# A change to a kernel

A Trainium2 kernel in raw Bass. Each change is traced through the code before it is run; then its result is given, and at the end why.

## The inputs

From the reference program:

~~~python
kernel_name = 'mk_macaron_d1_jaxref_r8_591c04'
~~~

The reference program's inputs, by name, type and shape:

~~~text
L0_attn_x: float32 [4, 512, 128]
L0_attn_Wa: float32 [128, 16]
L0_attn_ba: float32 [16]
L0_attn_We: float32 [128, 16]
L0_attn_be: float32 [16]
L0_attn_Wi: float32 [128, 128]
L0_attn_Wo: float32 [128, 128]
L0_attn_Wv: float32 [128, 128]
L0_attn_Wout: float32 [128, 128]
L0_attn_chi: float32 [16]
L0_attn_beta_p: float32 [16]
L0_attn_iv_p: float32 [16]
L0_attn_ov_p: float32 [16]
L0_ffn_gate_w: float32 [128, 8]
L0_ffn_Wg: float32 [8, 128, 256]
L0_ffn_Wu: float32 [8, 128, 256]
L0_ffn_Wd: float32 [8, 256, 128]
~~~

## The kernel

This version passes the check below. Parts that the changes do not touch are left out, as marked.

~~~python
import math
from contextlib import ExitStack
import concourse.bass as bass
from concourse import mybir
P = 128
F32 = mybir.dt.float32
F32R = mybir.dt.float32r
F16 = mybir.dt.float16
BF16 = mybir.dt.bfloat16
U32 = mybir.dt.uint32
I32 = mybir.dt.int32
ALU = mybir.AluOpType
ACT = mybir.ActivationFunctionType
AX = mybir.AxisListType
LOWEST = -3.0e38
LN_EPS = 1e-5
SUM_EPS = 1e-8
class Steps:
    def __init__(self, eng, sem, turn=0, per=0):
        self.eng, self.sem, self.before, self.n, self.per = eng, sem, turn * per, 0, per
    def did(self, ins):
        self.n += 1
        ins.then_inc(self.sem, 1)
    def settle(self):
        self.eng.wait_ge(self.sem, self.before + self.n)
    def end_turn(self):
        assert self.n == self.per, (self.n, self.per)
def macaron_block(nc, x_in, Wa, ba, We, be, Wi, Wo, Wv, Wout, chi, beta_p, iv_p, ov_p, gate_w, Wg, Wu, Wd, out):
    B, S, D = x_in.shape
    H = Wa.shape[1]
    DH = D // H
    E, _, I = Wg.shape
    K = max(1, int(S / E * 2))
    C = S // P
    CL = C // 2
    T = B * C
    BE = B * E
    MI = I // P
    G = 4
    HG = H // G
    PAIRS = HG // 2
    VW = 32
    SCORE_SCALE = 1.0 / math.sqrt(DH)
    assert D == P and K == P and S == 512 and DH == 8 and H == 16 and MI == 2 and E == 8 and BE == 32
    with ExitStack() as ctx:
        def sb(name, shape, dt=F32):
            return ctx.enter_context(nc.sbuf_tensor(name, shape, dt))
        def sem(name):
            return ctx.enter_context(nc.semaphore(name))
# ... lines 50 to 53 left out
        earlier = sb("earlier", [P, P], F16)
# ... lines 55 to 91 left out
        slot = sb("slot", [P, C, BE], F16)
# ... lines 93 to 108 left out
        q_stack = sb("q_stack", [P, G, PAIRS, S], F32R)
        k_stack = sb("k_stack", [P, G, HG, S], F32R)
        v_ext = sb("v_ext", [P, G, C, HG, VW])
        neg_max = sb("neg_max", [P, G, C, HG])
        max_rows = sb("max_rows", [HG, 2, S], F32R)
# ... lines 114 to 125 left out
        wy_lo = part_hi[:].rearrange("p u q (b d) -> p u (q b) d", d=D)[:, :, B:2 * B]
        place = q_stack[:].rearrange("p (u b) q s -> p u (b q) s", u=2)
        moeT = combined[:].rearrange("p (b c) d -> p b (c d)", b=B)
        w_rot = sb("w_rot", [P, D])
        hp = sb("hp", [P, 16])
        row_i = sb("row_i", [P, 2], I32)
        parts_dram = nc.dram_tensor("parts_dram", [2, B, H, DH, 4, S], F32, kind="Internal").ap()
        zero_rows_dram = nc.dram_tensor("zero_rows_dram", [PAIRS, S], F32, kind="Internal").ap()
        ps = ctx.enter_context(nc.psum_tensor("ps", [P, 8, 512], F32))
# ... lines 135 to 143 left out
        def by(n, name):
            return [sem(f"{name}{i}") for i in range(n)]
        dve_norm, var_ready, std_ready = by(3, "dve_norm"), by(3, "var_ready"), by(3, "std_ready")
        xn_ready, xn_turned, xnT_ready = by(3, "xn_ready"), by(3, "xn_turned"), by(3, "xnT_ready")
        pool_halves, halves_ready = by(2, "pool_halves"), by(2, "halves_ready")
        logits_ready, dve_route, shifted_ready = by(2, "logits_ready"), by(2, "dve_route"), by(2, "shifted_ready")
# ... lines 150 to 167 left out
        qk_projected, qk_hi_ready, qk_lo_ready = sem("qk_projected"), sem("qk_hi_ready"), sem("qk_lo_ready")
        hi_stored, lo_stored = ([by(2, f"{name}_stored{u}_") for u in range(2)] for name in ("hi", "lo"))
        vae_projected, vae_ready = sem("vae_projected"), sem("vae_ready")
        gate_exp_ready, gate_one_ready, gates_ready = sem("gate_exp_ready"), sem("gate_one_ready"), sem("gates_ready")
        swap_ready, wout_swapped, dve_rot, act_rot, rot_ready = (
            sem("swap_ready"), sem("wout_swapped"), sem("dve_rot"), sem("act_rot"), sem("rot_ready"))
        stacks_loaded, max_rows_loaded = by(G, "stacks_loaded"), by(G, "max_rows_loaded")
        max_scores_ready = sem("max_scores_ready")
        max_taken = sem("max_taken")
        max_turned, max_rows_ready = sem("max_turned"), sem("max_rows_ready")
        scores_ready = sem("scores_ready")
        probs_ready = sem("probs_ready")
        probs_used = sem("probs_used")
        values_ready = sem("values_ready")
        heads_copied = sem("heads_copied")
        heads_turned = sem("heads_turned")
        dve_heads = sem("dve_heads")
        heads_normed = sem("heads_normed")
        combined_turned, combinedT_ready = sem("combined_turned"), sem("combinedT_ready")
        attention_out, x_attended = sem("attention_out"), sem("x_attended")
        head_starts = [(hidden_ready[l], MI) for l in range(2)] + [(weighted_ready[l], 1) for l in range(2)] + [
            (scatter_done[l], 2) for l in range(2)] + [
            (max_taken, 2), (scores_ready, 1), (probs_ready, 2), (probs_used, 2), (heads_copied, 1),
            (heads_turned, 2), (heads_normed, 1)]
        MAX_UNITS = HG * C
        EXP_UNITS = HG * 2
        TURN_BANK, OUT_BANK = (0, 0, 0, 4), (1, 1, 1, 5)
        NORM_AT = 13
        def after(i, o, per, more=0):
            return i * (2 * per) + (per * o + more)
        block = ctx.enter_context(nc.Block())
        @block.sync
        def _(sp):
            for b in range(B):
                sp.dma_start(x[:, b * C:(b + 1) * C, :], x_in[b].rearrange("(c p) d -> p c d", p=P)).then_inc(x_loaded[b], 16)
            sp.dma_start(gate_sb[:], gate_w).then_inc(gate_loaded, 16)
            def load_expert(l, e, u):
                sp.dma_start(wg_sb[:, u:u + 1, :], Wg.rearrange("e d i -> d e i")[:, bass.ds(e, 1), :]).then_inc(expert_loaded[l][u], 16)
                sp.dma_start(wu_sb[:, u:u + 1, :], Wu.rearrange("e d i -> d e i")[:, bass.ds(e, 1), :]).then_inc(expert_loaded[l][u], 16)
                sp.dma_start(wd_sb[:, u:u + 1], Wd.rearrange("e (m p) d -> p e m d", p=P)[:, bass.ds(e, 1)]).then_inc(expert_loaded[l][u], 16)
            load_expert(0, 0, 0)
            load_expert(0, 1, 1)
            for dst, src in ((wi_sb[:], Wi), (wo_sb[:], Wo), (wvae_sb[:, 0:D], Wv), (wvae_sb[:, D:D + H], Wa),
                             (wvae_sb[:, D + H:], We), (wout_sb[:], Wout),
                             (bias_row[:, D:D + H], ba.rearrange("(a h) -> a h", a=1).broadcast_to([P, H])),
# ... lines 213 to 217 left out
            def load_experts(l):
                with sp.Fori(1, E // 2) as i:
                    for u in range(2):
                        sp.wait_ge(down_done[l], 2 * i + (u - 1))
                        load_expert(l, 2 * i + u, u)
            load_experts(0)
            sp.wait_ge(consts_made, 7)
            sp.dma_start(zero_rows_dram, zeros[0:PAIRS].bitcast(F32).rearrange("p (a t) -> p a t", a=1).broadcast_to([PAIRS, 2, S // 2])).then_inc(zero_rows_stored, 16)
            def store_parts(b):
                for qk in range(2):
                    blocks = parts_dram[qk, b].rearrange("h d (m n) t -> m n (h d) t", m=2)
                    for half, (parts, ready, stored) in enumerate(((part_hi, qk_hi_ready, hi_stored), (part_lo, qk_lo_ready, lo_stored))):
                        sp.wait_ge(ready, 2 * b + qk + 1)
                        twice = blocks[half] if qk == 0 else blocks[:, half]
                        sp.dma_start(twice.rearrange("n r t -> r n t"),
                                     parts[:, b % 2, qk, :].bitcast(F32).unsqueeze(1).broadcast_to([P, 2, S])).then_inc(stored[b % 2][qk], 16)
            def load_stacks(b, g):
                for qk in range(2):
                    rows = parts_dram[qk].rearrange("b (g pp jj) d a t -> g jj b (d a) pp t", g=G, pp=PAIRS)
                    for jj in range(2):
                        at = slice(64 * jj, 64 * jj + 4 * DH)
                        stack = q_stack[at, g] if qk == 0 else k_stack[at, g].rearrange("r (pp jj) t -> r jj pp t", jj=2)[:, jj]
                        sp.dma_start(stack.bitcast(F32), rows[g, jj, bass.ds(b, 1)].squeeze(0)).then_inc(stacks_loaded[g], 16)
            def clear_max_rows(g):
                for jj in range(2):
                    sp.dma_start(q_stack[64 * jj + 4 * DH:64 * jj + 4 * DH + 1, g].bitcast(F32), zero_rows_dram).then_inc(stacks_loaded[g], 16)
            def load_max_rows(n, g):
                sp.wait_ge(max_rows_ready, n + 1)
                for jj in range(2):
                    sp.dma_start(q_stack[64 * jj + 32:64 * jj + 33, g].bitcast(F32),
                                 max_rows[2 * jj:2 * jj + 2, g % 2, :].bitcast(F32)).then_inc(max_rows_loaded[g], 16)
            sp.wait_ge(scattered[0], B)
            sp.wait_ge(zero_rows_stored, 16)
            sp.wait_ge(attention_consts, 3)
            for g in range(G):
                clear_max_rows(g)
            store_parts(0)
            store_parts(1)
            for g in range(G):
                for qk in range(2):
                    sp.wait_ge(hi_stored[0][qk], 16)
                    sp.wait_ge(lo_stored[0][qk], 16)
                load_stacks(0, g)
                if g < 2:
                    store_parts(2 + g)
            load_max_rows(0, 0)
            for u in range(2):
                for qk in range(2):
                    sp.wait_ge(hi_stored[u][qk], 16 * B // 2)
                    sp.wait_ge(lo_stored[u][qk], 16 * B // 2)
            load_max_rows(1, 1)
            with sp.Fori(0, B - 1) as b:
                for step in range(1, G + 1):
                    n = b * G + step
                    sp.wait_ge(scores_ready, n * EXP_UNITS + 1)
                    clear_max_rows((step + 3) % G)
                    load_stacks(b + 1, (step + 3) % G)
                    load_max_rows(n + 1, (step + 1) % G)
            for step in range(1, G - 1):
                load_max_rows((B - 1) * G + step + 1, step + 1)
            sp.wait_ge(down_done[0], E)
            load_expert(1, 0, 0)
            load_expert(1, 1, 1)
            load_experts(1)
            for b in range(B):
                sp.wait_ge(x_added[1], b + 1)
                sp.dma_start(out[b].rearrange("(c p) d -> p c d", p=P), x[:, b * C:(b + 1) * C, :]).then_inc(out_stored, 16)
            sp.wait_ge(out_stored, 16 * B)
        @block.gpsimd
        def _(pool):
# ... lines 288 to 307 left out
            def attention_constants():
                nc.gpsimd.memset(bias_row[:, 0:D], 0.0).then_inc(pool_consts, 1)
                nc.gpsimd.memset(v_ext[:], 0.0).then_inc(pool_consts, 1)
                nc.gpsimd.memset(k_stack[:].bitcast(F32), 0.0).then_inc(pool_consts, 1)
                pool.wait_ge(pool_consts, 5)
                nc.gpsimd.memset(v_ext[:, :, :, :, DH + 1:DH + 2], 1.0).then_inc(attention_consts, 1)
                for jj in range(2):
                    pool.wait_ge(attention_consts, 1 + jj)
                    ones_rows = k_stack[64 * jj + 4 * DH:64 * jj + 4 * DH + 1].rearrange("r g (pp jj) t -> r g jj pp t", jj=2)[:, :, jj]
                    nc.gpsimd.memset(ones_rows.bitcast(F32), 1.0).then_inc(attention_consts, 1)
            def halves(l):
                for b in range(B):
                    t = slice(b * C, (b + 1) * C)
                    pool.wait_ge(xn_ready[2 * l], C * (b + 1))
                    nc.gpsimd.tensor_copy(xn_hi[:, t], xn[:, t]).then_inc(pool_halves[l], 1)
                    pool.wait_ge(pool_halves[l], b + 1)
                    nc.gpsimd.tensor_tensor(xn_lo[:, t], xn[:, t], xn_hi[:, t], ALU.subtract).then_inc(halves_ready[l], 1)
# ... lines 325 to 347 left out
            def extend_values(b):
                for g in range(G):
                    if not isinstance(b, int):
                        pool.wait_ge(probs_used, b * (2 * G) + (2 * (g - G) + 4))
                    heads = slice(g * HG, (g + 1) * HG)
                    ex = expression[:, bass.ds(b * C, C), heads].unsqueeze(3)
                    v = vae[:, bass.ds(b * C, C), g * HG * DH:(g + 1) * HG * DH].rearrange("p c (j d) -> p c j d", d=DH)
                    nc.gpsimd.tensor_tensor(v_ext[:, g, :, :, 0:DH], v, ex.broadcast_to([P, C, HG, DH]), ALU.mult).then_inc(values_ready, 1)
                    nc.gpsimd.tensor_copy(v_ext[:, g, :, :, DH:DH + 1], ex).then_inc(values_ready, 1)
            extend_values(0)
# ... lines 358 to 362 left out
        def _(act):
            def root(n, b):
                t = slice(b * C, (b + 1) * C)
                act.wait_ge(var_ready[n], b + 1)
                nc.scalar.activation(std[:, t], mean_var[:, t, 1], ACT.Sqrt).then_inc(std_ready[n], 1)
            def copy_xnT(n, b):
                act.wait_ge(xn_turned[n], b + 1)
                nc.scalar.copy(xnT[:, b, :], ps[:, b, :]).then_inc(xnT_ready[n], 1)
            def rotation():
                act.wait_ge(attn_weights_loaded, 16 * 12)
                nc.scalar.activation(hp[:, 0:3], head_params[:, 0:3], ACT.Exp, scale=-1.0).then_inc(act_rot, 1)
                nc.scalar.activation(hp[:, 3:4], head_params[:, 3:4], ACT.Tanh).then_inc(act_rot, 1)
                act.wait_ge(rot_ready, 1)
                nc.scalar.activation(hp[:, 10:12], hp[:, 8:10], ACT.Sin).then_inc(act_rot, 1)
            def route(l):
                act.wait_ge(shifted_ready[l], 1)
                nc.scalar.activation(expo[:], shifted[:], ACT.Exp).then_inc(exp_ready[l], 1)
                if l == 0:
                    rotation()
                for n in range(2 * B):
                    b, first = n // 2, 4 * (n % 2)
                    act.wait_ge(gathered[l], b + 1)
                    nc.scalar.copy(picked[:, first:first + 4, b, :],
                                   ps[:, 4 + n % 4, :].rearrange("p (e s) -> p e s", e=4)).then_inc(picked_ready[l], 1)
            def experts(l):
                def silus(i, o):
                    for m in range(MI):
                        act.wait_ge(gate_up_done[l], after(i, o, 2 * MI, 2 * m + 1))
                        act.wait_ge(hidden_ready[l], after(i, o, MI, m + 1))
                        nc.scalar.activation(silu[:, m, :], ps[:, 4 + 2 * m, :], ACT.Silu).then_inc(silu_ready[l], 1)
                def copy_down(i, o):
                    act.wait_ge(down_done[l], after(i, o, 1, 1))
                    nc.scalar.copy(down_out[:], ps[:, 6, :]).then_inc(down_copied[l], 1)
                silus(0, 0)
                with act.Fori(0, E // 2 - 1) as i:
                    for o in (1, 2):
                        copy_down(i, o - 1)
                        silus(i, o)
                copy_down(0, E - 2)
                silus(0, E - 1)
                copy_down(0, E - 1)
                for b in range(B):
                    act.wait_ge(scattered[l], b + 1)
                    nc.scalar.mul(moeT[:, b, :], ps[:, b, :], 0.5).then_inc(moeT_ready[l], 1)
            root(0, 0)
            for b in range(B):
                if b < B - 1:
                    root(0, b + 1)
                copy_xnT(0, b)
            route(0)
            experts(0)
            def copy_qk_hi(b):
                for qk in range(2):
                    act.wait_ge(qk_projected, 2 * b + qk + 1)
                    if b >= 2:
                        act.wait_ge(hi_stored[b % 2][qk], 16 * (b // 2))
                    nc.scalar.copy(part_hi[:, b % 2, qk, :], ps[:, 4 + qk, :]).then_inc(qk_hi_ready, 1)
            root(1, 0)
            root(1, 1)
            copy_xnT(1, 0)
            root(1, 2)
            copy_qk_hi(0)
            copy_xnT(1, 1)
            root(1, 3)
            copy_xnT(1, 2)
            copy_qk_hi(1)
            copy_xnT(1, 3)
            copy_qk_hi(2)
            copy_qk_hi(3)
            act.wait_ge(vae_ready, T // 2)
            nc.scalar.activation(gate_exp, vae[:, :, D:], ACT.Exp, scale=-1.0).then_inc(gate_exp_ready, 1)
            def copy_max_rows(n, slot):
                act.wait_ge(max_turned, n + 1)
                nc.scalar.copy(max_rows[:, slot, :], ps[0:HG, 7, :]).then_inc(max_rows_ready, 1)
            copy_max_rows(0, 0)
            def copy_heads(n, slot):
                act.wait_ge(probs_used, n * 2 + 4)
                act.wait_ge(heads_turned, n + 1)
                nc.scalar.copy(heads_out[:, slot, :], ps[:, 6, :]).then_inc(heads_copied, 1)
            def attend(n, g, has_before, has_next):
                for k in range(EXP_UNITS):
                    banks = slice(2 + 2 * (k % 2), 4 + 2 * (k % 2))
                    act.wait_ge(scores_ready, n * EXP_UNITS + (k + 2))
                    act.wait_ge(probs_used, n * 2 + (k // 4 + 1))
                    nc.scalar.activation(probs[:, k].rearrange("p c s -> p (c s)"), ps[:, banks, :].rearrange("p c s -> p (c s)"),
                                         ACT.Exp, scale=SCORE_SCALE).then_inc(probs_ready, 1)
                    if k == 1 and has_next:
                        copy_max_rows(n + 1, (g + 1) % 2)
                    if k == 3 and has_before:
                        copy_heads(n - 1, (g - 1) % 2)
            attend(0, 0, False, True)
            with act.Fori(0, B - 1) as b:
                for step in range(1, G + 1):
                    attend(b * G + step, step % G, True, True)
# ... lines 457 to 469 left out
        def _(dve):
            def norm_stats(n, b, steps):
                tiles = range(b * C, (b + 1) * C)
                for t in tiles:
                    steps.did(nc.vector.bn_stats(out=stats[:, t, :], in_=x[:, t, :]))
                steps.settle()
                for t in tiles:
                    steps.did(nc.vector.bn_aggr(out=mean_var[:, t, :], in_=stats[:, t, :]))
                steps.settle()
                v = mean_var[:, b * C:(b + 1) * C, 1]
                nc.vector.tensor_scalar(v, v, LN_EPS, None, ALU.add).then_inc(var_ready[n], 1)
            def norm_apply(n, b, steps):
                t0 = slice(b * C, (b + 1) * C)
                dve.wait_ge(std_ready[n], b + 1)
                steps.did(nc.vector.reciprocal(rstd[:, t0], std[:, t0]))
                steps.settle()
                for t in range(b * C, (b + 1) * C):
                    nc.vector.tensor_scalar(xn[:, t, :], x[:, t, :], mean_var[:, t, 0:1], rstd[:, t:t + 1],
                                            ALU.subtract, ALU.mult).then_inc(xn_ready[n], 1)
            def rotation_angles(steps):
# ... lines 490 to 493 left out
                for s in range(2):
                    nc.vector.tensor_copy(swapped[:, :, s], straight[:, :, 1 - s]).then_inc(swap_ready, 1)
                steps.did(nc.vector.tensor_scalar(row_i[:, 1:2], row_i[:, 0:1], 4, None, ALU.bitwise_and))
                dve.wait_ge(act_rot, 2)
                steps.did(nc.vector.tensor_scalar(hp[:, 0:3], hp[:, 0:3], 1.0, None, ALU.add))
                steps.settle()
                steps.did(nc.vector.tensor_scalar(hp[:, 15:16], row_i[:, 1:2], -0.5, 1.0, ALU.mult, ALU.add))
# ... lines 501 to 506 left out
                steps.settle()
                nc.vector.tensor_scalar(hp[:, 9:10], hp[:, 7:8], math.pi / 2, None, ALU.add).then_inc(rot_ready, 1)
            def rotation_rows(steps):
                steps.did(nc.vector.tensor_tensor(hp[:, 12:13], hp[:, 5:6], hp[:, 6:7], ALU.mult))
# ... lines 511 to 523 left out
            def route(l):
# ... lines 525 to 577 left out
                steps.settle()
                nc.vector.scalar_tensor_tensor(out=slot[:], in0=slot_before[:], scalar=1.0, in1=taken[:],
                                               op0=ALU.add, op1=ALU.mult).then_inc(slot_ready[l], 1)
                dve.wait_ge(slot_ready[l], 1)
                for b in range(B):
                    for c in range(C):
                        nc.vector.tensor_tensor(pick[:, b, c], slot_row[:].unsqueeze(1).broadcast_to([P, E, K]),
                                                slot[:, c, b * E:(b + 1) * E].unsqueeze(2).broadcast_to([P, E, K]),
                                                ALU.is_equal).then_inc(pick_ready[l], 1)
                dve.wait_ge(facts_gathered[l], 1)
                facts_by_slot = ps[:, 1, 0:5 * BE].rearrange("p (r w) -> p r w", w=5)
                nc.vector.tensor_reduce(indexT[:].rearrange("p b e -> p (b e)"), facts_by_slot[:, :, 0:2], AX.X, ALU.add).then_inc(slot_facts_ready[l], 1)
                nc.vector.tensor_reduce(gateT[:].rearrange("p b e -> p (b e)"), facts_by_slot[:, :, 2:5], AX.X, ALU.add).then_inc(slot_facts_ready[l], 1)
            def experts(l):
                def make_place(i, o):
                    u = o % 2
                    dve.wait_ge(scatter_done[l], after(i, o, 1, 1))
                    for b in range(B):
                        nc.vector.tensor_scalar(place[:, u, b, :], token_row[:], indexT[:, b, bass.ds(2 * i + o, 1)], None,
                                                ALU.is_equal).then_inc(place_ready[l], 1)
                def gate_times_up(i, o):
                    u = o % 2
                    for m in range(MI):
                        dve.wait_ge(silu_ready[l], after(i, o, MI, m + 1))
                        dve.wait_ge(gate_up_done[l], after(i, o, 2 * MI, 2 * m + 2))
                        nc.vector.tensor_tensor(hidden[:, u, m, :], silu[:, m, :], ps[:, 5 - m, :], ALU.mult).then_inc(hidden_ready[l], 1)
                def weigh(i, o, before=True):
                    u = o % 2
                    dve.wait_ge(down_turned[l], after(i, o, 1, 1))
                    if before:
                        dve.wait_ge(scatter_ready[l], after(i, o, 2))
                    nc.vector.tensor_tensor(weighted[:], ps[:, 7, :].rearrange("p (b d) -> p b d", b=B),
                                            gateT[:, :, bass.ds(2 * i + o, 1)].broadcast_to([P, B, D]), ALU.mult).then_inc(weighted_ready[l], 1)
                    dve.wait_ge(weighted_ready[l], after(i, o, 1, 2))
                    dve.wait_ge(scatter_done[l], after(i, o, 1, 1))
                    nc.vector.tensor_copy(wy_hi[:, u], weighted[:]).then_inc(scatter_ready[l], 1)
                    dve.wait_ge(scatter_ready[l], after(i, o, 2, 1))
                    nc.vector.tensor_tensor(wy_lo[:, u], weighted[:], wy_hi[:, u].bitcast(F32), ALU.subtract).then_inc(scatter_ready[l], 1)
                gate_times_up(0, 0)
                dve.wait_ge(slot_facts_ready[l], 2)
                make_place(0, 0)
                gate_times_up(0, 1)
                weigh(0, 0, before=False)
                make_place(0, 1)
                with dve.Fori(0, E // 2 - 1) as i:
                    for o in (2, 3):
                        gate_times_up(i, o)
                        weigh(i, o - 1)
                        make_place(i, o)
                weigh(0, E - 1)
            def add_moe(l, b):
                dve.wait_ge(moe_turned[l], b + 1)
                xs = x[:, b * C:(b + 1) * C, :].rearrange("p c d -> p (c d)")
                nc.vector.tensor_tensor(xs, xs, ps[:, 4 + b, :], ALU.add).then_inc(x_added[l], 1)
            def take_max(n, g, u):
                col, qt = u // C, u % C
                dve.wait_ge(max_scores_ready, n * MAX_UNITS + (u + 1))
                nc.vector.tensor_reduce(neg_max[:, g, qt, col:col + 1], ps[:, u % 2, :], AX.X, ALU.max, negate=True).then_inc(max_taken, 1)
            def take_maxima(n):
                for u in range(MAX_UNITS):
                    take_max(n, n, u)
            steps = Steps(dve, dve_norm[0])
            for b in range(B):
                dve.wait_ge(x_loaded[b], 16)
                norm_stats(0, b, steps)
                if b > 0:
                    norm_apply(0, b - 1, steps)
            norm_apply(0, B - 1, steps)
            route(0)
            experts(0)
            def split_qk_lo(b):
                for qk in range(2):
                    dve.wait_ge(qk_hi_ready, 2 * b + qk + 1)
                    if b >= 2:
                        dve.wait_ge(lo_stored[b % 2][qk], 16 * (b // 2))
                    nc.vector.tensor_tensor(part_lo[:, b % 2, qk, :], ps[:, 4 + qk, :], part_hi[:, b % 2, qk, :].bitcast(F32),
                                            ALU.subtract).then_inc(qk_lo_ready, 1)
            def add_bias(b):
                for w in range(2):
                    n = 2 * b + w
                    dve.wait_ge(vae_projected, n + 1)
                    nc.vector.tensor_tensor(vae[:, 2 * n:2 * n + 2, :], ps[:, 6 + w, 0:2 * (D + 2 * H)].rearrange("p (t f) -> p t f", t=2),
                                            bias_row[:].unsqueeze(1).broadcast_to([P, 2, D + 2 * H]), ALU.add).then_inc(vae_ready, 1)
            steps = Steps(dve, dve_norm[1])
            for b in range(B):
                add_moe(0, b)
                dve.wait_ge(x_added[0], b + 1)
                norm_stats(1, b, steps)
                if b > 0:
                    norm_apply(1, b - 1, steps)
            split_qk_lo(0)
            norm_apply(1, B - 1, steps)
            dve.wait_ge(attention_consts, 3)
            add_bias(0)
            for b in range(1, B):
                split_qk_lo(b)
                add_bias(b)
            take_maxima(0)
            dve.wait_ge(gate_exp_ready, 1)
            nc.vector.tensor_scalar(gate_one, gate_exp, 1.0, None, ALU.add).then_inc(gate_one_ready, 1)
            dve.wait_ge(gate_one_ready, 1)
            nc.vector.reciprocal(expression[:], gate_one[:, :, H:]).then_inc(gates_ready, 1)
            nc.vector.tensor_scalar(z_weight[:], gate_one[:, :, 0:H], SUM_EPS, None, ALU.mult).then_inc(gates_ready, 1)
            dve.wait_ge(gates_ready, 2)
            def norm_heads(b, g, steps, between=lambda: None):
                n = b * G + g
                dve.wait_ge(heads_turned, n + 3)
                o = ps[:, 7, :].rearrange("p (c j w) -> p c j w", c=C, j=HG)
                zw = z_weight[:, bass.ds(b * C, C), g * HG:(g + 1) * HG]
                steps.did(nc.vector.tensor_tensor(den_a[:], o[:, :, :, DH + 1], zw, ALU.mult))
                between()
                steps.settle()
                steps.did(nc.vector.tensor_tensor(den_b[:], o[:, :, :, DH], den_a[:], ALU.add))
                between()
                steps.settle()
                steps.did(nc.vector.reciprocal(den_r[:], den_b[:]))
                between()
                steps.settle()
                dst = combined[:, bass.ds(b * C, C), g * HG * DH:(g + 1) * HG * DH].rearrange("p c (j d) -> p c j d", j=HG)
                nc.vector.tensor_tensor(dst, o[:, :, :, 0:DH], den_r[:].unsqueeze(3).broadcast_to([P, C, HG, DH]),
                                        ALU.mult).then_inc(heads_normed, 1)
            def attend(b, step, steps, has_max):
                n = b * G + step
                units = iter(range(MAX_UNITS) if has_max else ())
                def take(count):
                    for _ in range(count):
                        u = next(units, None)
                        if u is not None:
                            take_max(n + 2, (step + 2) % G, u)
                take(NORM_AT)
                if step > 0:
                    norm_heads(b, step - 1, steps, lambda: take(1))
                take(MAX_UNITS)
            take_maxima(1)
            attend(0, 0, None, True)
            with dve.Fori(0, B - 1) as b:
                steps = Steps(dve, dve_heads, b, 3 * G)
# ... lines 715 to 717 left out
            def copy_combined(b):
                dve.wait_ge(combined_turned, b + 1)
                nc.vector.tensor_copy(combinedT[:, b, :], ps[:, TURN_BANK[b], :]).then_inc(combinedT_ready, 1)
            def add_attention(b):
                dve.wait_ge(attention_out, b + 1)
                xs = x[:, b * C:(b + 1) * C, :].rearrange("p c d -> p (c d)")
                nc.vector.tensor_tensor(xs, xs, ps[:, OUT_BANK[b], :], ALU.add).then_inc(x_attended, 1)
                dve.wait_ge(x_attended, b + 1)
                norm_stats(2, b, norm_steps)
# ... lines 727 to 749 left out
        def _(pe):
            def chunk(c):
                return slice(c * P, (c + 1) * P)
            def turn_xn(n, b):
                for c in range(C):
                    pe.wait_ge(xn_ready[n], C * b + c + 1)
                    last = nc.tensor.transpose(ps[:, b, chunk(c)], xn[:, C * b + c, :], ident[:])
                last.then_inc(xn_turned[n], 1)
            def logits(l, b):
                pe.wait_ge(xnT_ready[2 * l], b + 1)
                for c in range(C):
                    col = ((c % CL * 2 + c // CL) * B + b) * E
                    last = nc.tensor.matmul(ps[:, 4, col:col + E], xnT[:, b, chunk(c)], gate_sb[:], start=True, stop=True)
                last.then_inc(logits_ready[l], 1)
            def route(l):
# ... lines 765 to 768 left out
                if l == 0:
                    pe.wait_ge(swap_ready, 2)
                    pe.wait_ge(attn_weights_loaded, 16 * 12)
                    nc.tensor.matmul(ps[:, 7, 0:D], swap_rows[:], wout_sb[:], start=True, stop=True).then_inc(wout_swapped, 1)
                pe.wait_ge(threshold_ready[l], 1)
                nc.tensor.transpose(ps[:, 6, 0:BE], threshold_row[:], ident[0:BE, 0:BE]).then_inc(threshold_turned[l], 1)
                pe.wait_ge(consts_made, 7)
                pe.wait_ge(marks_ready[l], 4)
# ... lines 777 to 803 left out
            def experts(l):
                pe.wait_ge(picked_ready[l], 2 * B)
                def gate_up(i, o):
                    u = o % 2
                    pe.wait_ge(expert_loaded[l][u], 48 * i + 48 * (o // 2) + 48)
                    rhs = picked[:, bass.ds(2 * i + o, 1)].rearrange("p e b s -> p (e b s)")
                    for m in range(MI):
                        cols = slice(m * P, (m + 1) * P)
                        if m == 1 and o > 0:
                            pe.wait_ge(down_copied[l], after(i, o, 1))
                        nc.tensor.matmul(ps[:, 4 + 2 * m, :], wg_sb[:, u, cols], rhs, start=True, stop=True).then_inc(gate_up_done[l], 1)
                        if m == 1:
                            pe.wait_ge(silu_ready[l], after(i, o, MI, 1))
                        nc.tensor.matmul(ps[:, 5 - m, :], wu_sb[:, u, cols], rhs, start=True, stop=True).then_inc(gate_up_done[l], 1)
                def down(i, o):
                    u = o % 2
                    pe.wait_ge(hidden_ready[l], after(i, o, MI, 2 * MI))
                    for m in range(MI):
                        last = nc.tensor.matmul(ps[:, 6, :], wd_sb[:, u, m, :], hidden[:, u, m, :], start=(m == 0), stop=(m == MI - 1))
                    last.then_inc(down_done[l], 1)
                def turn_down(i, o):
                    pe.wait_ge(down_copied[l], after(i, o, 1, 1))
                    pe.wait_ge(weighted_ready[l], after(i, o, 1, 1))
                    for b in range(B):
                        last = nc.tensor.transpose(ps[:, 7, chunk(b)], down_out[:, chunk(b)], ident[:])
                    last.then_inc(down_turned[l], 1)
                def scatter(i, o, final):
                    u = o % 2
                    pe.wait_ge(place_ready[l], after(i, o, B, B))
                    pe.wait_ge(scatter_ready[l], after(i, o, 2, 2))
                    for b in range(B):
                        nc.tensor.matmul(ps[:, b, :], wy_hi[:, u, b, :], place[:, u, b, :], start=False, stop=False, skip_group_check=True)
                        last = nc.tensor.matmul(ps[:, b, :], wy_lo[:, u, b, :], place[:, u, b, :], start=False, stop=final, skip_group_check=True)
                        if final:
                            last.then_inc(scattered[l], 1)
                    if not final:
                        last.then_inc(scatter_done[l], 1)
                gate_up(0, 0)
                pe.wait_ge(slot_facts_ready[l], 2)
                for b in range(B):
                    nc.tensor.matmul(ps[:, b, :], zeros[:, 0:P], zeros[:], start=True, stop=True)
                down(0, 0)
                gate_up(0, 1)
# ... lines 847 to 858 left out
                for b in range(B):
                    pe.wait_ge(moeT_ready[l], b + 1)
                    for c in range(C):
                        last = nc.tensor.transpose(ps[:, 4 + b, chunk(c)], moeT[:, b, chunk(c)], ident[:])
                    last.then_inc(moe_turned[l], 1)
            pe.wait_ge(ident_made, 1)
            turn_xn(0, 0)
            pe.wait_ge(gate_loaded, 16)
            for b in range(1, B):
                turn_xn(0, b)
                logits(0, b - 1)
            logits(0, B - 1)
            route(0)
            experts(0)
            def project_qk(b):
                pe.wait_ge(xnT_ready[1], b + 1)
                if b == 0:
                    pe.wait_ge(x_added[0], 2)
                for qk, w in enumerate((wi_sb, wo_sb)):
                    if b > 0:
                        pe.wait_ge(qk_lo_ready, 2 * (b - 1) + qk + 1)
                    nc.tensor.matmul(ps[:, 4 + qk, :], w[:], xnT[:, b, :], start=True, stop=True).then_inc(qk_projected, 1)
            def project_vae(b):
                if b == 0:
                    pe.wait_ge(x_added[0], B)
                for w in range(2):
                    if b > 0:
                        pe.wait_ge(vae_ready, 2 * (b - 1) + w + 1)
                    for c in range(2):
                        f = slice(c * (D + 2 * H), (c + 1) * (D + 2 * H))
                        last = nc.tensor.matmul(ps[:, 6 + w, f], xnT[:, b, chunk(2 * w + c)], wvae_sb[:], start=True, stop=True)
                    last.then_inc(vae_projected, 1)
            turn_xn(1, 0)
            project_qk(0)
            turn_xn(1, 1)
            turn_xn(1, 2)
            project_vae(0)
            project_qk(1)
            project_vae(1)
            turn_xn(1, 3)
            for b in (2, 3):
                project_qk(b)
                project_vae(b)
            def max_scores(n, g, u):
                col, qt = u // C, u % C
                jj, pp = col // 2, col % 2
                pe.wait_ge(max_taken, n * MAX_UNITS + (u + 1))
                nc.tensor.matmul(ps[:, u % 2, :], q_stack[:, g, pp, chunk(qt)], k_stack[:, g, 2 * pp + jj, :],
                                 start=True, stop=True).then_inc(max_scores_ready, 1)
            def turn_max(n, g, normed):
                pe.wait_ge(max_taken, n * MAX_UNITS + (MAX_UNITS + 2))
                if normed is not None:
                    pe.wait_ge(heads_normed, normed)
                for qt in range(C):
                    last = nc.tensor.transpose(ps[0:HG, 7, chunk(qt)], neg_max[:, g, qt, :], ident[:])
                last.then_inc(max_turned, 1)
            def scores(n, g, k):
                cp, j = k // 4, k % 4
                pe.wait_ge(probs_ready, n * EXP_UNITS + (k + 1))
                for cc in range(2):
                    last = nc.tensor.matmul(ps[:, 2 + 2 * (k % 2) + cc, :], k_stack[:, g, j, chunk(2 * cp + cc)], q_stack[:, g, j // 2, :],
                                            start=True, stop=True)
                last.then_inc(scores_ready, 1)
                return last
            def products(n, g, cp, cc):
                pe.wait_ge(probs_ready, n * EXP_UNITS + (4 * cp + 4 + 2))
                if cp == 0 and cc == 0:
                    pe.wait_ge(values_ready, 2 * n + 2)
                    pe.wait_ge(heads_copied, n + 1)
                for j in range(HG):
                    last = nc.tensor.matmul(ps[32 * j:32 * j + 32, 6, :], v_ext[:, g, 2 * cp + cc, j, :], probs[:, 4 * cp + j, cc, :],
                                            start=(cp == 0 and cc == 0), stop=(cp == 1 and cc == 1))
                if cc == 1:
                    last.then_inc(probs_used, 1)
            def turn_heads(n, g, rows):
                pe.wait_ge(heads_copied, n + 2)
                pe.wait_ge(max_rows_ready, rows)
                pe.wait_ge(heads_normed, n + 1)
                for qt in range(C):
                    last = nc.tensor.transpose(ps[:, 7, chunk(qt)], heads_out[:, g % 2, chunk(qt)], ident[:])
                last.then_inc(heads_turned, 1)
            def attend(b, step, first=False, last_batch=False):
                g, n = step % G, b * G + step
                pe.wait_ge(max_rows_loaded[g], (b + step // G) * 32 + 32)
                has_max = not last_batch or step < 2
                if has_max:
                    pe.wait_ge(stacks_loaded[(g + 2) % G], (b + (step + 2) // G) * 96 + 96)
                has_next = not last_batch or step < G - 1
                for k in range(EXP_UNITS):
                    scores(n, g, k)
                    if has_max:
                        max_scores(n + 2, (g + 2) % G, 2 * k)
                    if k == 0 and has_next:
                        turn_max(n + 1, (g + 1) % G, None if first else n)
                    if last_batch and step > 1:
                        done = 2 * (step - 2) + k // 4
                        if k % 4 == 0 and done < B - 1:
                            turn_combined(done)
                        if k % 4 == 2 and done < B - 1:
                            project_out(done)
                    if not first and k in (1, 3):
                        products(n - 1, (g - 1) % G, 1, k // 2)
                    if k in (5, 7):
                        products(n, g, 0, k // 2 - 2)
                    if not first and k == 6:
                        turn_heads(n - 1, g - 1, n + (2 if has_next else 1))
                    if has_max:
                        max_scores(n + 2, (g + 2) % G, 2 * k + 1)
            for n in range(2):
                pe.wait_ge(stacks_loaded[n], 96)
                for u in range(MAX_UNITS):
                    max_scores(n, n, u)
                if n == 0:
                    pe.wait_ge(vae_ready, 2 * B)
                    turn_max(0, 0, None)
            pe.wait_ge(qk_lo_ready, 2 * B)
            attend(0, 0, first=True)
            with pe.Fori(0, B - 1) as b:
                for step in range(1, G + 1):
                    attend(b, step)
            def turn_combined(b):
                pe.wait_ge(heads_normed, G * (b + 1) + 1)
                if 0 < b < B - 1:
                    pe.wait_ge(combinedT_ready, b)
                for c in range(C):
                    last = nc.tensor.transpose(ps[:, TURN_BANK[b], chunk(c)], combined[:, C * b + c, :], ident[:])
                last.then_inc(combined_turned, 1)
            def project_out(b):
                pe.wait_ge(combinedT_ready, b + 1)
                if 0 < b < B - 1:
                    pe.wait_ge(x_attended, b)
                for c in range(C):
                    last = nc.tensor.matmul(ps[:, OUT_BANK[b], chunk(c)], combinedT[:, b, chunk(c)], w_rot[:], start=True, stop=True)
                last.then_inc(attention_out, 1)
            for step in range(1, G):
# ... lines 994 to 1010 left out
_INS = ["L0_attn_x", "L0_attn_Wa", "L0_attn_ba", "L0_attn_We", "L0_attn_be", "L0_attn_Wi", "L0_attn_Wo", "L0_attn_Wv",
        "L0_attn_Wout", "L0_attn_chi", "L0_attn_beta_p", "L0_attn_iv_p", "L0_attn_ov_p", "L0_ffn_gate_w", "L0_ffn_Wg",
        "L0_ffn_Wu", "L0_ffn_Wd"]
_OUTS = [((4, 512, 128), "float32")]
def kernel(**inputs):
# ... lines 1016 to 1021 left out
    for name in _INS:
        a = _np.ascontiguousarray(inputs[name])
        arrays[f"in_{name}_dram"] = a
        args.append(nc.dram_tensor(f"in_{name}_dram", a.shape, _mybir.dt.from_np(a.dtype), kind="ExternalInput").ap())
    for i, (shape, dtype) in enumerate(_OUTS):
        dt = _mybir.dt.from_np(_np.dtype(dtype))
        args.append(nc.dram_tensor(f"out_{i}_dram", shape, dt, kind="ExternalOutput").ap())
# ... lines 1029 to 1033 left out
~~~

## The check

Each version is built for the chip and then run in the instruction-level simulator with its race detector on. The run must end, and the outputs must be finite and agree with the reference within bounds. A version can fail by a data race, a semaphore race, a deadlock, NaN or inf, wrong values, a read of memory that it has not written, or a refusal by the build. The simulator fills memory that was never written with NaN and refuses most reads of bytes that still belong to an earlier tile.

## Change 1, to the kernel above

~~~diff
--- before.py
+++ after.py
@@ -191,6 +191,7 @@
             (heads_turned, 2), (heads_normed, 1)]
         MAX_UNITS = HG * C
         EXP_UNITS = HG * 2
+        FIRST_BANKS = 4
         TURN_BANK, OUT_BANK = (0, 0, 0, 4), (1, 1, 1, 5)
         NORM_AT = 13
         def after(i, o, per, more=0):
@@ -252,20 +253,21 @@
             for g in range(G):
                 clear_max_rows(g)
             store_parts(0)
+            for qk in range(2):
+                sp.wait_ge(hi_stored[0][qk], 16)
+                sp.wait_ge(lo_stored[0][qk], 16)
+            load_stacks(0, 0)
             store_parts(1)
-            for g in range(G):
-                for qk in range(2):
-                    sp.wait_ge(hi_stored[0][qk], 16)
-                    sp.wait_ge(lo_stored[0][qk], 16)
+            for g in range(1, G):
                 load_stacks(0, g)
-                if g < 2:
-                    store_parts(2 + g)
             load_max_rows(0, 0)
+            store_parts(2)
+            store_parts(3)
+            load_max_rows(1, 1)
             for u in range(2):
                 for qk in range(2):
                     sp.wait_ge(hi_stored[u][qk], 16 * B // 2)
                     sp.wait_ge(lo_stored[u][qk], 16 * B // 2)
-            load_max_rows(1, 1)
             with sp.Fori(0, B - 1) as b:
                 for step in range(1, G + 1):
                     n = b * G + step
@@ -417,6 +419,9 @@
                     if b >= 2:
                         act.wait_ge(hi_stored[b % 2][qk], 16 * (b // 2))
                     nc.scalar.copy(part_hi[:, b % 2, qk, :], ps[:, 4 + qk, :]).then_inc(qk_hi_ready, 1)
+            def copy_max_rows(n, slot):
+                act.wait_ge(max_turned, n + 1)
+                nc.scalar.copy(max_rows[:, slot, :], ps[0:HG, 7, :]).then_inc(max_rows_ready, 1)
             root(1, 0)
             root(1, 1)
             copy_xnT(1, 0)
@@ -428,13 +433,10 @@
             copy_qk_hi(1)
             copy_xnT(1, 3)
             copy_qk_hi(2)
+            copy_max_rows(0, 0)
             copy_qk_hi(3)
             act.wait_ge(vae_ready, T // 2)
             nc.scalar.activation(gate_exp, vae[:, :, D:], ACT.Exp, scale=-1.0).then_inc(gate_exp_ready, 1)
-            def copy_max_rows(n, slot):
-                act.wait_ge(max_turned, n + 1)
-                nc.scalar.copy(max_rows[:, slot, :], ps[0:HG, 7, :]).then_inc(max_rows_ready, 1)
-            copy_max_rows(0, 0)
             def copy_heads(n, slot):
                 act.wait_ge(probs_used, n * 2 + 4)
                 act.wait_ge(heads_turned, n + 1)
@@ -629,13 +631,13 @@
                 dve.wait_ge(moe_turned[l], b + 1)
                 xs = x[:, b * C:(b + 1) * C, :].rearrange("p c d -> p (c d)")
                 nc.vector.tensor_tensor(xs, xs, ps[:, 4 + b, :], ALU.add).then_inc(x_added[l], 1)
-            def take_max(n, g, u):
+            def take_max(n, g, u, banks=2):
                 col, qt = u // C, u % C
                 dve.wait_ge(max_scores_ready, n * MAX_UNITS + (u + 1))
-                nc.vector.tensor_reduce(neg_max[:, g, qt, col:col + 1], ps[:, u % 2, :], AX.X, ALU.max, negate=True).then_inc(max_taken, 1)
+                nc.vector.tensor_reduce(neg_max[:, g, qt, col:col + 1], ps[:, u % banks, :], AX.X, ALU.max, negate=True).then_inc(max_taken, 1)
             def take_maxima(n):
                 for u in range(MAX_UNITS):
-                    take_max(n, n, u)
+                    take_max(n, n, u, FIRST_BANKS)
             steps = Steps(dve, dve_norm[0])
             for b in range(B):
                 dve.wait_ge(x_loaded[b], 16)
@@ -669,10 +671,12 @@
             norm_apply(1, B - 1, steps)
             dve.wait_ge(attention_consts, 3)
             add_bias(0)
-            for b in range(1, B):
+            split_qk_lo(1)
+            add_bias(1)
+            take_maxima(0)
+            for b in (2, 3):
+                add_bias(b)
                 split_qk_lo(b)
-                add_bias(b)
-            take_maxima(0)
             dve.wait_ge(gate_exp_ready, 1)
             nc.vector.tensor_scalar(gate_one, gate_exp, 1.0, None, ALU.add).then_inc(gate_one_ready, 1)
             dve.wait_ge(gate_one_ready, 1)
@@ -879,11 +883,14 @@
                         pe.wait_ge(qk_lo_ready, 2 * (b - 1) + qk + 1)
                     nc.tensor.matmul(ps[:, 4 + qk, :], w[:], xnT[:, b, :], start=True, stop=True).then_inc(qk_projected, 1)
             def project_vae(b):
+                pe.wait_ge(xnT_ready[1], b + 1)
                 if b == 0:
                     pe.wait_ge(x_added[0], B)
                 for w in range(2):
                     if b > 0:
                         pe.wait_ge(vae_ready, 2 * (b - 1) + w + 1)
+                    if b == 3 and w == 1:
+                        pe.wait_ge(max_rows_ready, 1)
                     for c in range(2):
                         f = slice(c * (D + 2 * H), (c + 1) * (D + 2 * H))
                         last = nc.tensor.matmul(ps[:, 6 + w, f], xnT[:, b, chunk(2 * w + c)], wvae_sb[:], start=True, stop=True)
@@ -896,14 +903,14 @@
             project_qk(1)
             project_vae(1)
             turn_xn(1, 3)
-            for b in (2, 3):
-                project_qk(b)
-                project_vae(b)
-            def max_scores(n, g, u):
+            project_qk(2)
+            project_vae(2)
+            def max_scores(n, g, u, banks=2):
                 col, qt = u // C, u % C
                 jj, pp = col // 2, col % 2
-                pe.wait_ge(max_taken, n * MAX_UNITS + (u + 1))
-                nc.tensor.matmul(ps[:, u % 2, :], q_stack[:, g, pp, chunk(qt)], k_stack[:, g, 2 * pp + jj, :],
+                if banks == 2 or n * MAX_UNITS + u >= 2:
+                    pe.wait_ge(max_taken, n * MAX_UNITS + (u + 3 - banks))
+                nc.tensor.matmul(ps[:, u % banks, :], q_stack[:, g, pp, chunk(qt)], k_stack[:, g, 2 * pp + jj, :],
                                  start=True, stop=True).then_inc(max_scores_ready, 1)
             def turn_max(n, g, normed):
                 pe.wait_ge(max_taken, n * MAX_UNITS + (MAX_UNITS + 2))
@@ -964,14 +971,20 @@
                         turn_heads(n - 1, g - 1, n + (2 if has_next else 1))
                     if has_max:
                         max_scores(n + 2, (g + 2) % G, 2 * k + 1)
-            for n in range(2):
+            def first_maxima(n):
                 pe.wait_ge(stacks_loaded[n], 96)
                 for u in range(MAX_UNITS):
-                    max_scores(n, n, u)
-                if n == 0:
-                    pe.wait_ge(vae_ready, 2 * B)
-                    turn_max(0, 0, None)
+                    max_scores(n, n, u, FIRST_BANKS)
+            pe.wait_ge(xnT_ready[1], B)
+            first_maxima(0)
+            pe.wait_ge(vae_ready, 2 * 3)
+            turn_max(0, 0, None)
+            project_vae(3)
+            project_qk(3)
+            first_maxima(1)
+            pe.wait_ge(vae_ready, 2 * B)
             pe.wait_ge(qk_lo_ready, 2 * B)
+            pe.wait_ge(max_taken, 2 * MAX_UNITS + 2)
             attend(0, 0, first=True)
             with pe.Fori(0, B - 1) as b:
                 for step in range(1, G + 1):
~~~

### Trace

1. The hunks, in order.
- Constant: `FIRST_BANKS = 4`.
- SP: waits for `hi_stored[0]`/`lo_stored[0]` move before `store_parts(1)`; `load_stacks(0, 0)` comes first; `store_parts(2)`, `store_parts(3)` move behind `load_max_rows(0, 0)`, and `load_max_rows(1, 1)` before the waits for 32.
- ACT: `copy_max_rows(0, 0)` now stands between `copy_qk_hi(2)` and `copy_qk_hi(3)`.
- DVE: `take_max` gets `banks`; `take_maxima` uses 4. `take_maxima(0)` moves before b = 2, 3, where `add_bias` precedes `split_qk_lo`.
- PE: `project_vae` gains waits on `xnT_ready[1]` and, at b = 3, w = 1, on `max_rows_ready`. `max_scores` gets banks and a conditional wait.
- PE: `first_maxima(0)`, `turn_max`, `project_vae(3)`, `project_qk(3)`, `first_maxima(1)`, three closing waits.

2. Is the four-bank rotation counted correctly? `head_starts` gives `max_taken` 2, and MAX_UNITS = 4 * 4 = 16. Unit U (global) needs the take of U-4, thus 2 + (U-3) = U-1, and the wait is `u + 3 - 4` plus 16n. U = 4 waits 3, so take 0 is done. U = 15 waits 14, so take 11 is done. U = 16 waits 15, so take 12 (bank 0) is done. U = 31 waits 30, so take 27 is done. U = 2 and 3 wait for 1 and 2, the head start; U = 0, 1 skip a wait that would be at most 0. The reader uses `u % banks` with 4 too, and 16 is a multiple of 4, so both sides name the same bank. The count closes.

3. Who else holds banks 0 to 3? `turn_xn(1, b)` writes bank b and ACT's `copy_xnT` reads it. `pe.wait_ge(xnT_ready[1], B)` precedes `first_maxima(0)`, so all four reads are finished. At the end `scores(0, 0, 0)` writes banks 2 and 3, last read by the takes of units 30 and 31. `pe.wait_ge(max_taken, 2 * MAX_UNITS + 2)` is 34 = 2 + 32, all takes. `max_scores(2, ...)` then goes back to two banks and waits for 33 and 34, already true. No two engines meet in a bank; the PSUM page of the Trainium skill makes that the requirement, since the chip does not arbitrate.

4. Bank 7. `add_bias(2)` w = 1 reads it and raises `vae_ready` to 6; PE waits for `2 * 3` = 6 and then `turn_max(0, 0, None)` writes `ps[0:HG, 7]`. ACT reads it in `copy_max_rows(0, 0)` and raises `max_rows_ready` to 1. `project_vae(3)` w = 1 waits for that 1 before writing bank 7. `add_bias(3)` brings `vae_ready` to 8, which PE awaits before `attend(0, 0)`, whose `turn_max(1, ...)` writes bank 7 again. Every handover is covered. Bank 6: `project_vae(3)` w = 0 waits for `vae_ready` 5, which is `add_bias(2)` w = 0; `products` comes after the wait for 8.

5. Banks 4 and 5. `project_qk(3)` waits for `qk_lo_ready` 5 and 6, the splits of b = 2, which themselves wait for `qk_hi_ready` 5 and 6, so both readers are done. `scores` with k = 1 follows `qk_lo_ready` 8. Closed.

6. Could the moved orders deadlock?
- PE reaches `project_qk(2)`: needs `qk_lo_ready` 3, 4 from `split_qk_lo(1)`, which stands before `take_maxima(0)`. `project_vae(2)` needs `vae_ready` 3, 4 from `add_bias(1)`, also before it.
- `first_maxima(0)` needs `stacks_loaded[0]` 96: 2 clears plus 4 loads, 6 * 16 = 96. SP gets there after `store_parts(0)`, needing only `qk_hi_ready` and `qk_lo_ready` of 2.
- DVE's `take_maxima(0)` needs PE only. Then `add_bias(2)` needs `vae_projected` 5, 6, raised by `project_vae(2)` before the maxima.
- `turn_max` needs 18 takes and `vae_ready` 6: available. ACT: `copy_qk_hi(2)` needs `qk_projected` 6 and `hi_stored[0]` 16, both available, then `max_turned` 1.
- DVE `split_qk_lo(2)` needs `qk_hi_ready` 5, 6, issued by ACT before its wait on `max_turned`. `add_bias(3)` needs `project_vae(3)`, which needs ACT's row copy. `project_qk(3)` needs `split_qk_lo(2)`, which stands before `add_bias(3)` on DVE. `split_qk_lo(3)` then needs `copy_qk_hi(3)`, which needs `qk_projected` 7, 8 and `hi_stored[1]` 16 from `store_parts(1)`, issued by SP early.
No cycle.

7. The tail. PE's `first_maxima(1)` runs four units, then needs DVE's `take_maxima(1)`, which follows `gate_exp_ready`. ACT gives that after `copy_qk_hi(3)` and `vae_ready` 8, both produced by PE instructions before `first_maxima(1)`. `stacks_loaded[1]` is complete from SP's loop over g = 1..3, which precedes `load_max_rows(0, 0)`. Closed.

8. Does SP stall? `load_max_rows(0, 0)` needs `max_rows_ready` 1, raised before `copy_qk_hi(3)`. `store_parts(2)` and `(3)` then need 5..8. `load_max_rows(1, 1)` needs 2, raised in ACT's `attend(0, 0)` at k = 1 after PE's `turn_max(1)`; PE enters with `max_rows_loaded[0]` 32 and `stacks_loaded[2]` 96, both already issued. The waits for 32 on `hi_stored` follow and precede every `load_stacks(b + 1, ...)`.

9. Are the store semaphores shared by DMAs in flight? The DMA page of the Trainium skill warns that a wait may be filled by a later DMA. `store_parts(2)` uses `stored[0]`, but it follows `qk_hi_ready` 5, for which ACT waited `hi_stored[0]` 16; the lo side is alike, and `store_parts(3)` follows `copy_qk_hi(3)` and `split_qk_lo(3)`, which waited for 16 on `stored[1]`. So the second 16 starts after the first is complete. `load_stacks(0, g)` reads batch 0 of `parts_dram`, landed, while `store_parts(1)` writes batch 1: disjoint.

10. Row 32 of `q_stack`: maxima must see zeros there. `load_max_rows(0, 0)` follows `turn_max(0)`, after all 16 matmuls of n = 0; `load_max_rows(1, 1)` follows `turn_max(1)`, after n = 1. `load_stacks` does not touch row 32. Values are unchanged.

11. `part_hi` and `xnT`: `copy_qk_hi(3)` overwrites half 1 after `qk_projected` 7, which PE gave after `qk_lo_ready` 5, later than `split_qk_lo(1)`. `project_vae(3)` now precedes `project_qk(3)`, and its own `xnT_ready[1]` wait covers its read.

12. Builder matters: inside `Fori`, `banks == 2` short-circuits, so no register expression is compared with 2. `copy_max_rows` is defined before its use and `first_maxima` after `max_scores`. No new buffer or operand kind appears. The parts of `route` and `experts` left out are not altered.

13. No fault was found. The riskiest new access is `scores` writing banks 2 and 3, just freed by the four-bank maxima, closed by `pe.wait_ge(max_taken, 2 * MAX_UNITS + 2)`; next is bank 7, closed by `pe.wait_ge(max_rows_ready, 1)`. The forecast is a pass.

Verdict before the run: it passes the check (chance of passing: 91 in 100).

### Result

The version passed the check.

## Why change 1 passed

A near version failed with a data race:

~~~text
PsumBankConflict: PSUM bank conflict (core 0): PE WRITE(ps) and the earlier Activation READ(ps) both use PSUM bank 3, partitions 0-31, and nothing orders them: the earlier instruction is Activation instruction #60 and engine PE is only synchronized with Activation instructions through #59.
Prior Instruction I-701 : ACT TensorCopy wait:S[xn_turned1]>=4 out=[dt.float32@xnT_set+1536:[[2048, 128], [1, 512]]] in=[dt.float32@ps_set+1536:[[4096, 128], [1, 512]]]  update:S[xnT_ready1]++1
[cut]
~~~

From that version to this one:

~~~diff
--- before.py
+++ after.py
@@ -976,4 +976,5 @@
                 for u in range(MAX_UNITS):
                     max_scores(n, n, u, FIRST_BANKS)
+            pe.wait_ge(xnT_ready[1], B)
             first_maxima(0)
             pe.wait_ge(vae_ready, 2 * 3)
~~~

The place where the near version breaks is bank 3 in the first maxima. `turn_xn(1, 3)` fills it and ACT's `copy_xnT(1, 3)` reads it. With `FIRST_BANKS = 4`, unit 3 of `first_maxima(0)` then writes it. Unit 3's own wait is `max_taken` 0 + 3 + 3 - 4 = 2, which the head start of 2 already meets, so it orders nothing against ACT. `project_vae(2)` waits only for `xnT_ready[1]` 3, which covers banks 0 to 2.

The line that holds is `pe.wait_ge(xnT_ready[1], B)`: B = 4, and the fourth increment belongs to `copy_xnT(1, 3)`.

The near version lacks only that line. Its message names PE's write against an ACT copy that reads `ps_set+1536`, writes `xnT_set+1536` and raises `xnT_ready1`: `copy_xnT(1, 3)`. "Only synchronized with Activation instructions through #59" fits the last copy of `copy_qk_hi(1)`, likely reached through `qk_lo_ready` 4. The PE instruction is not named; it is likely unit 3.

The message decides that this pair must be ordered. The Trainium skill's page "PSUM — Partial Sum Buffer" agrees: two engines on one bank and quadrant collide, and the hardware does not arbitrate. The pass settles nothing about the chip.

The trace in hindsight. The forecast was right. Step 3 decided it: it quoted `pe.wait_ge(xnT_ready[1], B)` as what finishes all four reads before the maxima. The near run confirms that the line is needed for bank 3.

Step 6 is false in "`turn_max` needs 18 takes": it needs a count of 18, which is 2 of head start plus 16 takes. Step 7 is false in "both produced by PE instructions": ACT makes `copy_qk_hi(3)` and DVE raises `vae_ready` in `add_bias`; the PE work that both need is issued before `first_maxima(1)`. Neither slip changes an outcome.

Step 13 ranked `scores` on banks 2 and 3 as riskiest; removing that wait was not run. No step guessed at left-out lines.

To carry over. When a rotation over PSUM banks is widened and moved earlier, check for each added bank which engine read it last, and that a wait covers that read; a head-start count on the rotation's own semaphore does not order other readers.
